# A change to a kernel

A Trainium2 kernel in raw Bass. Each change is traced through the code before it is run; then its result is given, and at the end why.

## The inputs

From the reference program:

~~~python
kernel_name = 'mk_decoder_preln_d1_seqx_r8_5eba38'
~~~

The reference program's inputs, by name, type and shape:

~~~text
x: float32 [2, 256, 512]
ctx_4096: float32 [2, 512, 512]
L0_attn_norm_w: float32 [512]
L0_attn_in_proj_w: float32 [18560, 512]
L0_attn_conv_w: float32 [10240, 4]
L0_attn_conv_b: float32 [10240]
L0_attn_dt_bias: float32 [128]
L0_attn_A_log: float32 [128]
L0_attn_Dp: float32 [128]
L0_attn_gnorm_w: float32 [8192]
L0_attn_out_proj_w: float32 [512, 8192]
L0_xattn_x1_scale: float32 [1]
L0_xattn_x1_zp: float32 [1]
L0_xattn_x2_scale: float32 [1]
L0_xattn_x2_zp: float32 [1]
L0_ffn_W: float32 [512, 512]
L0_ffn_b: float32 [512]
L0_ffn_A: float32 [512, 32]
L0_ffn_Bmat: float32 [32, 512]
L0_ffn_LiMEs: float32 [8, 32]
~~~

## The kernel

This version passes the check below. Parts that the changes do not touch are left out, as marked.

~~~python
import concourse.bass as bass
from concourse import mybir
from contextlib import ExitStack
D = 512
B, S = 2, 256
T = B * S
P = 128
TT = T // P
KT = D // P
HEADS, HD, GROUPS = 128, 64, 8
INNER = HEADS * HD
PAIRS = INNER // P
PPG = PAIRS // GROUPS
TAPS = 4
W_IN = 2 * KT * P
W_ALL = W_IN + D
N_PAR = 8
W_ROW = W_ALL + N_PAR
BC_W = 2 * KT * P
BC_ROW = BC_W + 2 * (TAPS + 1)
CTX = 512
EXPERTS, RANK = 8, 32
GATE = RANK + EXPERTS
MJ = S + P
EPS, EPS_RMS, EPS_G = 1e-5, 1e-5, 1e-5
CENTRE = 128.0
ROUND = 1.5 * 2.0 ** 23
OUT_SCALE = 16.0 / RANK
WARM_UP = 40
# ... lines 30 to 32 left out
def build(nc, x_d, ctx_d, wdt_d, dtpar_d, normw_d, wmain_d, wbc_d, quant_d, wffn_d, ffnb_d,
          gate_d, bmat_d, limes_d, limest_d, out_d):
    f32, f32r, bf16 = mybir.dt.float32, mybir.dt.float32r, mybir.dt.bfloat16
    ALU, ACT, AX = mybir.AluOpType, mybir.ActivationFunctionType, mybir.AxisListType
    ds = bass.ds
    with ExitStack() as ctx:
        def sb(name, shape, dt=f32):
            return ctx.enter_context(nc.sbuf_tensor(name, shape, dt))
        def sem(name):
            return ctx.enter_context(nc.semaphore(name))
        cs_dram = nc.dram_tensor("cs_rows", [HEADS, T], f32).ap()
        acc = sb("acc", [P, TT, D])
# ... lines 45 to 51 left out
        wout_hi = sb("wout_hi", [P, 4, D], f32r)
        wout_lo = sb("wout_lo", [P, 4, D], f32r)
        bc_raw = sb("bc_raw", [P, BC_ROW])
# ... lines 55 to 61 left out
        conv_bc = sb("conv_bc", [P, T])
# ... lines 63 to 68 left out
        y_hi = sb("y_hi", [P, 2, T], f32r)
        y_lo = sb("y_lo", [P, 2, T], f32r)
        sq = sb("sq", [P, 2, T])
        sqacc = sb("sqacc", [P, T])
        ms = sb("ms", [P, TT])
        rstd = sb("rstd", [P, TT])
        ident = sb("ident", [P, P])
        causal = sb("causal", [P, MJ])
        ones = sb("ones", [P, 1])
        onesb = sb("onesb", [P, P], bf16)
        half_neg = sb("half_neg", [P, TT])
        dtpar = sb("dtpar", [P, 2])
        negA = sb("negA", [P, 1])
        normw = sb("normw", [P, KT])
        stats = sb("stats", [P, TT, 6])
# ... lines 84 to 90 stand in the diff
        wffn_hi = sb("wffn_hi", [P, 2 * D], f32r)
        wffn_lo = sb("wffn_lo", [P, 2 * D], f32r)
        gate_raw = sb("gate_raw", [P, KT, GATE])
        gate_hi = sb("gate_hi", [P, KT, GATE], f32r)
# ... lines 95 to 105 stand in the diff
        rows = csx[:].rearrange("p r b h m -> p (r b h m)").rearrange("p (n t) -> p n t", t=T)
        wdt = rows[:, 0, :]
        residual = (yg[:, 0, :], yg[:, 1, :], sq[:, 0, :], sq[:, 1, :])
        wdt_hi, wdt_lo = y_hi[:, 0, :], y_lo[:, 0, :]
        dtT, csT = rows[:, 3, :], rows[:, 4, :]
        tmpA, tmpB, tmpC, onesT = rows[:, 1, :], rows[:, 2, :], rows[:, 5, :], v[:]
        qscaled, ctxsum = rows[:, 0:TT, :], rows[:, TT:TT + B, :]
        qT = hidT[:].rearrange("p r t -> p (r t)").bitcast(bf16).rearrange("p (t d) -> p t d", t=TT)
        qround = gate[:].rearrange("p r t -> p (r t)").bitcast(bf16).rearrange("p (t d) -> p t d", t=TT)
        identb = sb("identb", [P, P], bf16)
# ... lines 116 to 122 stand in the diff
        def ctxq(n):
            return ctx_raw[:, n - 1, :].bitcast(bf16)[:, 0:D] if n else ctx_first[:]
        def wffn(k, lower):
            if k < 2:
                return (wbc_lo if lower else wbc_hi)[:, k * D:(k + 1) * D]
            return (wffn_lo if lower else wffn_hi)[:, (k - 2) * D:(k - 1) * D]
        ps_out = ctx.enter_context(nc.psum_tensor("ps_out", [P, TT, D], f32))
        ps_h = ctx.enter_context(nc.psum_tensor("ps_h", [P, T], f32))
        ps_z = ctx.enter_context(nc.psum_tensor("ps_z", [P, T], f32))
        ps_y = ctx.enter_context(nc.psum_tensor("ps_y", [P, T], f32))
        ps_t = ctx.enter_context(nc.psum_tensor("ps_t", [P, T], f32))
        work = (ps_h, ps_z, ps_y, ps_t)
        x_in = [sem(f"x_in{t}") for t in range(TT)]
        wdt_in, pre_in, qpar_in, ctx_in = sem("wdt_in"), sem("pre_in"), sem("qpar_in"), sem("ctx_in")
        cs_out = sem("cs_out")
        w_in = [sem(f"w_in{i}") for i in range(4)]
        csx_in = [sem(f"csx_in{i}") for i in range(2)]
        bc_in, ffn_in, bmat_in, stored = sem("bc_in"), sem("ffn_in"), sem("bmat_in"), sem("stored")
        pre_dve, pre_act, pre_pool, pre_pe = sem("pre_dve"), sem("pre_act"), sem("pre_pool"), sem("pre_pe")
        pe_hid, pe_gate, pe_bc, pe_cb = sem("pe_hid"), sem("pe_gate"), sem("pe_bc"), sem("pe_cb")
        pe_tr, pe_y, pe_out, pe_ss = sem("pe_tr"), sem("pe_y"), sem("pe_out"), sem("pe_ss")
        act_tap, act_hid, act_gate = sem("act_tap"), sem("act_hid"), sem("act_gate")
        act_tapbc, act_bc, act_exp = sem("act_tapbc"), sem("act_bc"), sem("act_exp")
        act_yhi, act_sq = sem("act_yhi"), sem("act_sq")
        dve_conv, dve_convbc, dve_hiddt = sem("dve_conv"), sem("dve_convbc"), sem("dve_hiddt")
        low_win, low_wout, low_wbc, dve_cb = sem("low_win"), sem("low_wout"), sem("low_wbc"), sem("dve_cb")
        dve_m, dve_v, dve_yg, dve_ylo = sem("dve_m"), sem("dve_v"), sem("dve_yg"), sem("dve_ylo")
        dve_ms, dve_acc = sem("dve_ms"), sem("dve_acc")
        pool_win, pool_wout, pool_wbc = sem("pool_win"), sem("pool_wout"), sem("pool_wbc")
# ... lines 152 to 165 stand in the diff
                slot(eng, k, 0, k, True, False)
            with eng.Fori(1, GROUPS - 1) as g:
                for k in range(PPG):
                    slot(eng, PPG * g + k, g, k, False, False)
            for k in range(PPG):
                slot(eng, PPG * (GROUPS - 1) + k, GROUPS - 1, k, False, True)
        block = ctx.enter_context(nc.Block())
        @block.sync
        def _(eng):
            for t in range(TT):
                eng.dma_start(acc[:, t, :], x_d[t // 2, (t % 2) * P:(t % 2 + 1) * P, :]).then_inc(x_in[t], 16)
# ... lines 177 to 179 left out
            eng.dma_start(bc_raw[:], wbc_d[0]).then_inc(bc_in, 16)
# ... lines 181 to 222 left out
        def _(eng):
# ... lines 224 to 283 left out
            def slot(eng, s, g, k, first, last):
# ... lines 285 to 306 left out
                if k == 4:
                    eng.tensor_scalar(wbc_hi[:], bc_raw[:, 0:BC_W], 1.0, 0.0, ALU.mult, ALU.add).then_inc(pool_wbc, 1)
                    lower_bc(g + 2)
                sum_squares(s, g, k, first)
                if k == 1 and not first:
                    eng.wait_ge(dve_ms, g)
                    eng.tensor_tensor(rstd[:], ms[:], half_neg[:], ALU.pow).then_inc(pool_rstd, 1)
            def sum_squares(s, g, k, first):
                if k == 1 or (first and k == 0):
                    return
                eng.wait_ge(act_sq, s)
                if k == 2:
                    if late(g):
                        eng.wait_ge(pe_ss, g)
                    eng.tensor_tensor(sqacc[:], sq[:, 0, :], sq[:, 1, :], ALU.add).then_inc(pool_sq, 1)
                else:
# ... lines 323 to 363 stand in the diff
            eng.activation(wdt_hi, wdt, ACT.Copy).then_inc(pre_act, 1)
            eng.wait_ge(pre_in, 32)
            for k in range(KT):
                eng.wait_ge(pre_pe, k + 1)
                eng.activation(hT_hi[:, k, :], ps_out[:, k, :], ACT.Identity, scale=normw[:, k:k + 1]).then_inc(pre_act, 1)
            eng.wait_ge(pre_dve, DVE_ABS)
            eng.activation(tmpA, tmpA, ACT.Exp, scale=-1.0).then_inc(pre_act, 1)
            eng.activation(negA[:], dtpar[:, 1:2], ACT.Exp).then_inc(pre_act, 1)
            def tap_bc(which, g, bank, out):
                base = BC_W + which * (TAPS + 1)
# ... lines 374 to 376 left out
                eng.activation(out, bank[:], ACT.Identity, bias=bc_raw[:, base + TAPS:base + TAPS + 1],
                               scale=bc_raw[:, base + TAPS - 1:base + TAPS]).then_inc(act_tapbc, 1)
# ... lines 379 to 383 left out
            def tap(s, g, k):
# ... lines 385 to 389 left out
                eng.activation(conv[:], ps_h[:], ACT.Identity, bias=w_raw[:, r4, W_ALL + 4:W_ALL + 5],
                               scale=w_raw[:, r4, W_ALL + 3:W_ALL + 4]).then_inc(act_tap, 1)
# ... lines 392 to 426 left out
            def decays(s, k):
# ... lines 428 to 432 left out
                for b in range(B):
                    for h in range(2):
                        for t, lo, n in ((2 * b, 0, S), (2 * b + 1, S, P)):
                            done = eng.activation(decay[:, r2, b, h, lo:lo + n], csx[:, r2, b, h, lo:lo + n],
                                                  ACT.Exp, bias=cs_own[:, r2, t, h:h + 1])
                done.then_inc(act_exp, 1)
            def hidden(s, k):
                eng.wait_ge(dve_conv, 3 * s + 3)
# ... lines 441 to 443 left out
            def gates(s, k):
                eng.wait_ge(pe_gate, s + 1)
                if late(s - 1):
                    eng.wait_ge(dve_yg, s - 1)
                eng.activation(gate[:, k % 2, :], ps_z[:], ACT.Silu).then_inc(act_gate, 1)
# ... lines 449 to 455 stand in the diff
                q2, q4 = (k - 1) % 2, (k - 1) % 4
                eng.wait_ge(dve_yg, s)
                if late(s - 2):
                    eng.wait_ge(pe_out, s - 2)
                eng.activation(y_hi[:, q2, :], yg[:, q2, :], ACT.Copy,
                               scale=w_raw[:, q4, W_ALL + 6:W_ALL + 7]).then_inc(act_yhi, 1)
                if not (first and k < 3):
                    gs, ks = (g, k - 3) if k >= 3 else (g - 1, k - 3 + PPG)
# ... lines 464 to 532 stand in the diff
        @block.vector
        def _(eng):
            n_pre = [0]
            def pre(ins):
                n_pre[0] += 1
                ins.then_inc(pre_dve, 1)
            for t in range(TT):
                eng.wait_ge(x_in[t], 16)
                pre(eng.bn_stats(stats[:, t, :], acc[:, t, :]))
# ... lines 542 to 604 left out
            def slot(eng, s, g, k, first, last):
# ... lines 606 to 634 left out
                eng.tensor_tensor(decay[:, r2], decay[:, r2], cbm[:].unsqueeze(2).broadcast_to([P, B, 2, MJ]),
                                  ALU.mult).then_inc(dve_m, 1)
# ... lines 637 to 644 left out
            def conv_hidden(s, k):
                eng.wait_ge(act_tap, s + 1)
                convolve(conv[:], ps_h[:], w_raw[:, k % 4, W_ALL:W_ALL + TAPS], dve_conv, 3 * s)
            def constants():
                eng.wait_ge(qpar_in, 16)
                for n in range(2):
                    eng.reciprocal(qinv[:, n:n + 1], qpar[:, 2 * n:2 * n + 1]).then_inc(dve_half, 1)
# ... lines 652 to 660 stand in the diff
                eng.tensor_scalar(x, x, 0.0, 255.0, ALU.max, ALU.min).then_inc(dve_ctx, 1)
                eng.wait_ge(dve_ctx, 2 * k + 1)
                eng.tensor_scalar(ctxq(k), x, ROUND, -(ROUND + CENTRE), ALU.add, ALU.add).then_inc(dve_ctx, 1)
            def scale_hidden(s, k):
# ... lines 665 to 668 left out
                own = dt_tok[:, :, ds(2 * (s - 1), 2)].unsqueeze(3).broadcast_to([P, TT, 2, HD])
                eng.tensor_tensor(hid_dt[:, q2].rearrange("p t (h c) -> p t h c", h=2),
                                  ps_t[:].rearrange("p (t h c) -> p t h c", t=TT, h=2), own,
                                  ALU.mult).then_inc(dve_hiddt, 1)
# ... lines 673 to 685 left out
            def lower_y(s, k):
                q2, q4 = (k - 1) % 2, (k - 1) % 4
                eng.wait_ge(act_yhi, s)
                eng.scalar_tensor_tensor(out=y_lo[:, q2, :], in0=yg[:, q2, :],
                                         scalar=w_raw[:, q4, W_ALL + 6:W_ALL + 7],
                                         in1=y_hi[:, q2, :].bitcast(f32), op0=ALU.mult,
                                         op1=ALU.subtract).then_inc(dve_ylo, 1)
            def mean_squares(g):
                eng.wait_ge(pe_ss, g + 1)
                eng.tensor_scalar(ms[:], ps_t[:, 0:TT], 1.0 / (INNER // GROUPS), EPS_G, ALU.mult,
                                  ALU.add).then_inc(dve_ms, 1)
            def add_group(g):
                eng.wait_ge(pool_rstd, g + 1)
                eng.wait_ge(pe_out, PPG * (g + 1))
                for t in range(TT):
                    add_tile(t)
            def add_tile(t):
                eng.scalar_tensor_tensor(out=acc[:, t, :], in0=ps_out[:, t, :], scalar=rstd[:, t:t + 1],
                                         in1=acc[:, t, :], op0=ALU.mult, op1=ALU.add).then_inc(dve_acc, 1)
            slots(eng, slot)
# ... lines 706 to 776 stand in the diff
                n_mix[0] += 1
                ins.then_inc(mix_dve, 1)
# ... lines 779 to 823 stand in the diff
            eng.wait_ge(mix_act, 2)
            mix(eng.tensor_scalar(sg, sg, 1.0, None, ALU.add))
            settle()
            mix(eng.reciprocal(sg, sg))
# ... lines 828 to 842 stand in the diff
            eng.wait_ge(mix_act, 4)
            mix(eng.tensor_tensor(zst[2 * RANK:3 * RANK, :], zp, zst[0:RANK, :].bitcast(f32), ALU.subtract))
# ... lines 845 to 851 stand in the diff
            def tr(out, src, n=P):
                return nc.tensor.transpose(out, src, ident[:n, :n])
            def keep_up(bank, n):
                for _ in range(n):
                    mm(bank[:, 0:P], identb[:], identb[:], start=True, stop=True)
            eng.wait_ge(pre_pool, 9)
            keep_up(ps_t, WARM_UP)
# ... lines 859 to 892 left out
            def slot(eng, s, g, k, first, last):
# ... lines 894 to 929 left out
                for t in range(TT):
                    done = tr(ps_t[:, t * P:(t + 1) * P], hidT[:, r2, t * P:(t + 1) * P])
# ... lines 932 to 938 left out
            def scan_heads(s, k):
# ... lines 940 to 944 left out
                for b in range(B):
                    for src, lo, n in ((2 * b, 0, S), (2 * b + 1, S, P)):
                        for h in range(2):
                            done = mm(ps_y[h * HD:(h + 1) * HD, (b + 1) * S - n:(b + 1) * S],
# ... lines 949 to 951 left out
            def project_out(s, g, k):
                pair, q2, q4 = (k - 2) % PPG, (k - 2) % 2, (k - 2) % 4
                eng.wait_ge(dve_ylo, s - 1)
                for t in range(TT):
                    if k == 2 and late(TT * g):
                        eng.wait_ge(dve_acc, TT * (g - 1) + t + 1)
                    for n, (y, w) in enumerate(((y_hi, wout_hi), (y_hi, wout_lo), (y_lo, wout_hi))):
                        done = mm(ps_out[:, t, :], y[:, q2, t * P:(t + 1) * P], w[:, q4, :],
                                  start=pair == 0 and n == 0, stop=pair == PPG - 1 and n == 2)
                done.then_inc(pe_out, 1)
            def sum_channels(g):
                eng.wait_ge(pool_sq, (PPG - 1) * (g + 1))
                for t in range(TT):
                    done = mm(ps_t[:, t:t + 1], sqacc[:, t * P:(t + 1) * P], ones[:], start=True, stop=True)
                done.then_inc(pe_ss, 1)
            slots(eng, slot)
# ... lines 968 to 986 stand in the diff
                done.then_inc(c_mm, 1)
            def products(out, lower, upper, t, passes=(0, 1, 2)):
                for n in passes:
                    x, part = ((xT_hi, upper), (xT_hi, lower), (xT_lo, upper))[n]
                    for k in range(KT):
                        mm(out, x[:, t, k * P:(k + 1) * P], part(k), start=n == 0 and k == 0,
                           stop=n == 2 and k == KT - 1)
            def turn_rounded(t):
                eng.wait_ge(q_round, t + 1)
                eng.wait_ge(dve_acc, TT * (GROUPS - 1) + t + 1)
                bank = ps_out[:, t, :].bitcast(bf16)
                for k in range(KT):
# ... lines 999 to 1012 stand in the diff
            def gate_columns(t):
                eng.wait_ge(n_lo, t + 1)
                eng.wait_ge(gate_low, 1)
                n = 0
                for w, x in ((gate_hi, xT_hi), (gate_hi, xT_lo), (gate_lo, xT_hi)):
                    for k in range(KT):
                        done = mm(ps_out[0:GATE, t, 0:P], w[:, k, :], x[:, t, k * P:(k + 1) * P], start=n == 0,
                                  stop=n == 3 * KT - 1)
                        n += 1
# ... lines 1022 to 1038 stand in the diff
            gate_columns(0)
# ... lines 1040 to 1070 stand in the diff
            eng.wait_ge(bst_done, 2)
            for t in range(TT):
                mm(work[t][:], zst[:, t * P:(t + 1) * P], bst, start=False, stop=True,
                   skip_group_check=True).then_inc(d_mm, 1)
DVE_VAR = 2 * TT + 2
DVE_H = DVE_VAR + 1 + TT
DVE_HT = DVE_H + KT
DVE_R = DVE_HT + TT + 1
DVE_V = DVE_R + 1
DVE_ABS = DVE_V + 1
DVE_ONEP = DVE_ABS + 1
DVE_CS = DVE_ONEP + 4 + B
# ... lines 1083 to 1091 stand in the diff
    import numpy as np
    a = {k: np.asarray(x) for k, x in i.items()}
    def by_width(w):
        return w.T.reshape(KT, P, -1).transpose(1, 0, 2)
    win, conv_w, conv_b = a["L0_attn_in_proj_w"], a["L0_attn_conv_w"], a["L0_attn_conv_b"]
    gates, hidden = win[:INNER], win[INNER:2 * INNER]
    gn = GROUPS * P
    rows_b, rows_c = win[2 * INNER:2 * INNER + gn], win[2 * INNER + gn:2 * INNER + 2 * gn]
    rows_dt = win[2 * INNER + 2 * gn:]
    wout = a["L0_attn_out_proj_w"].T
# ... lines 1102 to 1149 left out
~~~

## The check

Each version is built for the chip and then run in the instruction-level simulator with its race detector on. The run must end, and the outputs must be finite and agree with the reference within bounds. A version can fail by a data race, a semaphore race, a deadlock, NaN or inf, wrong values, a read of memory that it has not written, or a refusal by the build. The simulator fills memory that was never written with NaN and refuses most reads of bytes that still belong to an earlier tile.

## Change 1, to the kernel above

~~~diff
--- before.py
+++ after.py
@@ -84,7 +84,9 @@
         mv = sb("mv", [P, TT, 2])
         qpar = sb("qpar", [P, 4])
         qinv = sb("qinv", [P, 2])
-        qcon = sb("qcon", [P, 4])
+        qcon = sb("qcon", [P, 6])
+        unround = sb("unround", [P, 1])
+        onesf = sb("onesf", [2, P])
         rowsum = sb("rowsum", [P, TT])
         ctx_raw = sb("ctx_raw", [P, B * CTX // P, D])
         ctx_first = sb("ctx_first", [P, D], bf16)
@@ -95,11 +97,11 @@
         gate_lo = sb("gate_lo", [P, KT, GATE], f32r)
         lnv = sb("lnv", [P, 2, TT])
         lnr = sb("lnr", [P, 2, TT])
+        shiftq = sb("shiftq", [P, TT])
         biasb = sb("biasb", [P, D])
-        odd = sb("odd", [P, 1])
         limes = sb("limes", [EXPERTS, RANK])
         limesT = sb("limesT", [RANK, EXPERTS])
-        ffn_small = sb("ffn_small", [P, 9, TT, EXPERTS])
+        ffn_small = sb("ffn_small", [P, 9, B, EXPERTS])
         ffn_one = sb("ffn_one", [P, 8, TT])
         normed = decay[:].rearrange("p r b h m -> p (r b h m)")[:, 0:TT * D].rearrange("p (t d) -> p t d", t=TT)
         hnorm = w_raw[:, 2:4].rearrange("p r w -> p (r w)")[:, 0:TT * D].rearrange("p (t d) -> p t d", t=TT)
@@ -116,7 +118,7 @@
         xT_hi, xT_lo = wout_hi, wout_lo
         zh = v[0:GATE, :]
         zp = conv[0:RANK, :]
-        wT = conv_bc[0:EXPERTS, :]
+        wT = conv_bc[0:EXPERTS, 0:T // 2]
         bmat = sqacc[0:RANK, :]
         zst = y_hi[0:3 * RANK, 0, :]
         bst = y_lo[0:3 * RANK, 0, :]
@@ -152,14 +154,15 @@
         pool_own, pool_sel = sem("pool_own"), sem("pool_sel")
         pool_sq, pool_rstd = sem("pool_sq"), sem("pool_rstd")
         act_ctx, dve_ctx, dve_half = sem("act_ctx"), sem("dve_ctx"), sem("dve_half")
-        c_mm, c_sum, r_sum, r_add = sem("c_mm"), sem("c_sum"), sem("r_sum"), sem("r_add")
+        c_mm, c_sum, r_sum, out_tile = sem("c_mm"), sem("c_sum"), sem("r_sum"), sem("out_tile")
         bst_done, bstlo_done, gate_split, gate_low = sem("bst_done"), sem("bstlo_done"), sem("gate_split"), sem("gate_low")
+        ffn_split, ffn_low = sem("ffn_split"), sem("ffn_low")
         ln_step, ln_var, ln_root, ln_out = sem("ln_step"), sem("ln_var"), sem("ln_root"), sem("ln_out")
-        q_scaled, q_step, q_round = sem("q_scaled"), sem("q_step"), sem("q_round")
-        q_tr, q_copy, x_shift = sem("q_tr"), sem("q_copy"), sem("x_shift")
+        q_shift, q_scaled, q_whole, q_round = sem("q_shift"), sem("q_scaled"), sem("q_whole"), sem("q_round")
+        q_tr, q_copy = sem("q_tr"), sem("q_copy")
         x_mm, x_add, n_tr, n_hi, n_lo = sem("x_mm"), sem("x_add"), sem("n_tr"), sem("n_hi"), sem("n_lo")
         g_mm, g_copy, bias_add = sem("g_mm"), sem("g_copy"), sem("bias_add")
-        mix_dve, mix_act, mix_pool, mix_pe = sem("mix_dve"), sem("mix_act"), sem("mix_pool"), sem("mix_pe")
+        mix_dve, mix_act, mix_pe = sem("mix_dve"), sem("mix_act"), sem("mix_pe")
         d_mm, y_done, h_turned = sem("d_mm"), sem("y_done"), sem("h_turned")
         def slots(eng, slot):
             for k in range(PPG):
@@ -323,41 +326,22 @@
                     eng.wait_ge(pool_sq, (PPG - 1) * g + k - 2 if k else (PPG - 1) * (g - 1) + PPG - 2)
                     eng.tensor_tensor(sqacc[:], sqacc[:], sq[:, (k - 1) % 2, :], ALU.add).then_inc(pool_sq, 1)
             slots(eng, slot)
-            eng.wait_ge(bc_in, 16 * (GROUPS + 2))
-            eng.tensor_scalar(wffn_hi[:], bc_raw[:, 0:BC_W], 1.0, 0.0, ALU.mult, ALU.add).then_inc(pool_wbc, 1)
             eng.wait_ge(dve_ms, GROUPS)
-            eng.tensor_tensor(rstd[:], ms[:], half_neg[:], ALU.pow).then_inc(pool_rstd, 1)
+            eng.tensor_tensor(rstd[:, 0:1], ms[:, 0:1], half_neg[:, 0:1], ALU.pow).then_inc(pool_rstd, 1)
+            eng.tensor_tensor(rstd[:, 1:TT], ms[:, 1:TT], half_neg[:, 1:TT], ALU.pow).then_inc(pool_rstd, 1)
             def root(r, t):
                 eng.wait_ge(ln_var, TT * r + t + 1)
                 eng.tensor_tensor(lnr[:, r, t:t + 1], lnv[:, r, t:t + 1], half_neg[:, 0:1],
                                   ALU.pow).then_inc(ln_root, 1)
-            def shift(t):
-                eng.wait_ge(c_sum, 2)
-                eng.wait_ge(r_add, t + 1)
-                eng.tensor_tensor(qscaled[:, t, :], qscaled[:, t, :], ctxsum[:, t // 2, :], ALU.add).then_inc(x_shift, 1)
             def add_bias(t):
                 eng.wait_ge(ffn_in, 64)
-                eng.wait_ge(ln_out, TT + t + 1)
+                eng.wait_ge(ln_out, t + 1)
                 eng.tensor_tensor(acc[:, t, :], acc[:, t, :], biasb[:], ALU.add).then_inc(bias_add, 1)
-            for t in range(TT):
-                root(0, t)
-            eng.wait_ge(pool_wbc, GROUPS + 2)
-            eng.tensor_tensor(wffn_lo[:], bc_raw[:, 0:BC_W], wffn_hi[:].bitcast(f32), ALU.subtract).then_inc(low_wbc, 1)
-            eng.wait_ge(gate_split, 1)
-            eng.tensor_tensor(gate_lo[:], gate_raw[:], gate_hi[:].bitcast(f32), ALU.subtract).then_inc(gate_low, 1)
-            shift(0)
-            shift(1)
-            root(1, 0)
-            shift(2)
-            root(1, 1)
-            shift(3)
-            root(1, 2)
-            root(1, 3)
+            for r in range(2):
+                for t in range(TT):
+                    root(r, t)
             for t in range(TT):
                 add_bias(t)
-            eng.wait_ge(mix_dve, MIX_ABS)
-            eng.partition_all_reduce(ffn_one[:, 1, 0:2], ffn_one[:, 0, 0:2], P,
-                                     bass.bass_isa.ReduceOp.max).then_inc(mix_pool, 1)
         @block.scalar
         def _(eng):
             eng.wait_ge(wdt_in, 16)
@@ -449,7 +433,7 @@
             def scale_context(k):
                 if k == 0:
                     eng.wait_ge(ctx_in, 16)
-                    eng.wait_ge(dve_half, 6)
+                    eng.wait_ge(dve_half, 10)
                 eng.activation(ctx_raw[:, k, :], ctx_raw[:, k, :], ACT.Identity, bias=qpar[:, 3:4],
                                scale=qinv[:, 1:2]).then_inc(act_ctx, 1)
             def finish_y(s, g, k, first):
@@ -464,69 +448,76 @@
                     eng.wait_ge(pool_sq, (PPG - 1) * gs + max(ks, 1))
                 eng.activation(sq[:, q2, :], yg[:, q2, :], ACT.Square).then_inc(act_sq, 1)
             slots(eng, slot)
-            finish_y(PAIRS, GROUPS, 0, False)
+            eng.wait_ge(bc_in, 16 * (GROUPS + 2))
+            eng.activation(wffn_hi[:], bc_raw[:, 0:BC_W], ACT.Copy).then_inc(ffn_split, 1)
             eng.wait_ge(ffn_in, 64)
             eng.activation(gate_hi[:], gate_raw[:], ACT.Copy).then_inc(gate_split, 1)
+            finish_y(PAIRS, GROUPS, 0, False)
             def column_sums(b):
                 eng.wait_ge(c_mm, b + 1)
                 eng.wait_ge(act_exp, PAIRS)
-                eng.activation(ctxsum[:, b, :], work[2 + b][:], ACT.Identity, bias=qcon[:, 3:4],
-                               scale=qcon[:, 0:1]).then_inc(c_sum, 1)
-            def shifted(t):
-                eng.wait_ge(x_mm, t + 1)
-                eng.activation(rowsum[:, t:t + 1], ps_out[:, t, D // 2:D // 2 + 1], ACT.Copy,
-                               scale=qcon[:, 1:2]).then_inc(r_sum, 1)
-                eng.wait_ge(r_sum, t + 1)
-                eng.wait_ge(q_round, t + 1)
-                eng.activation(qscaled[:, t, :], work[t][:], ACT.Identity, bias=rowsum[:, t:t + 1]).then_inc(r_add, 1)
+                eng.activation(ctxsum[0:1, b, :], work[2 + b][0:1, :], ACT.Identity, bias=qcon[0:1, 3:4],
+                               scale=qcon[0:1, 0:1]).then_inc(c_sum, 1)
             def scaled(t):
-                eng.wait_ge(ln_out, t + 1)
+                eng.wait_ge(q_shift, t + 1)
                 eng.wait_ge(act_exp, PAIRS)
-                eng.activation(qscaled[:, t, :], normed[:, t, :], ACT.Identity, bias=qpar[:, 1:2],
-                               scale=qinv[:, 0:1]).then_inc(q_scaled, 1)
+                eng.activation(qscaled[:, t, :], acc[:, t, :], ACT.Relu, bias=shiftq[:, t:t + 1],
+                               scale=lnr[:, 0, t:t + 1]).then_inc(q_scaled, 1)
+            def centred(t):
+                eng.wait_ge(q_whole, t + 1)
+                eng.wait_ge(dve_yg, PAIRS)
+                eng.activation(qround[:, t, :], qscaled[:, t, :], ACT.Identity, bias=unround[:]).then_inc(q_round, 1)
             def q_turned(t):
                 eng.wait_ge(q_tr, t + 1)
                 eng.wait_ge(dve_v, PAIRS)
                 eng.activation(qT[:, t, :], ps_out[:, t, :].bitcast(bf16)[:, 0:D], ACT.Copy).then_inc(q_copy, 1)
+            def row_sums(t):
+                eng.wait_ge(x_mm, t + 1)
+                eng.activation(rowsum[:, t:t + 1], ps_out[:, t, D // 2:D // 2 + 1], ACT.Copy,
+                               scale=qcon[:, 5:6]).then_inc(r_sum, 1)
             def n_upper(t):
                 eng.wait_ge(n_tr, t + 1)
                 eng.activation(xT_hi[:, t, :], ps_out[:, t, :], ACT.Copy).then_inc(n_hi, 1)
+            def gate_copy(t):
+                eng.wait_ge(g_mm, t + 1)
+                eng.activation(zh[:, t * P:(t + 1) * P], ps_out[0:GATE, t, 0:P], ACT.Copy).then_inc(g_copy, 1)
             column_sums(0)
             column_sums(1)
             scaled(0)
             scaled(1)
+            centred(0)
             q_turned(0)
             scaled(2)
+            centred(1)
             q_turned(1)
-            shifted(0)
+            row_sums(0)
             scaled(3)
+            centred(2)
             q_turned(2)
-            shifted(1)
+            row_sums(1)
+            centred(3)
             q_turned(3)
-            shifted(2)
-            shifted(3)
+            row_sums(2)
             n_upper(0)
+            row_sums(3)
             n_upper(1)
-            eng.wait_ge(bmat_in, 16)
-            eng.wait_ge(dve_ylo, PAIRS)
-            eng.wait_ge(pe_out, PAIRS)
-            eng.activation(bst[0:RANK, :], bmat, ACT.Copy).then_inc(bst_done, 1)
-            eng.activation(bst[2 * RANK:3 * RANK, :], bmat, ACT.Copy).then_inc(bst_done, 1)
-            def gate_copy(t):
-                eng.wait_ge(g_mm, t + 1)
-                eng.activation(zh[:, t * P:(t + 1) * P], ps_out[0:GATE, t, 0:P], ACT.Copy).then_inc(g_copy, 1)
             gate_copy(0)
             n_upper(2)
             gate_copy(1)
             n_upper(3)
             gate_copy(2)
             gate_copy(3)
+            eng.wait_ge(bmat_in, 16)
+            eng.wait_ge(dve_ylo, PAIRS)
+            eng.wait_ge(out_tile, TT)
+            eng.activation(bst[0:RANK, :], bmat, ACT.Copy).then_inc(bst_done, 1)
+            eng.activation(bst[2 * RANK:3 * RANK, :], bmat, ACT.Copy).then_inc(bst_done, 1)
             eng.wait_ge(mix_dve, MIX_LOGITS)
             eng.activation(ffn_small[:, 3], ffn_small[:, 2], ACT.Exp).then_inc(mix_act, 1)
             eng.wait_ge(mix_dve, MIX_THRESH)
             eng.activation(ffn_small[:, 6], ffn_small[:, 5], ACT.Exp, scale=-2.0).then_inc(mix_act, 1)
-            eng.wait_ge(mix_pe, 2)
-            eng.activation(wT, ps_out[0:EXPERTS, 1, :], ACT.Copy).then_inc(mix_act, 1)
+            eng.wait_ge(mix_pe, 4)
+            eng.activation(wT, ps_out[0:EXPERTS, 1, 0:T // 2], ACT.Copy).then_inc(mix_act, 1)
             eng.wait_ge(mix_dve, MIX_ZP)
             eng.activation(zst[0:RANK, :], zp, ACT.Copy).then_inc(mix_act, 1)
             eng.activation(zst[RANK:2 * RANK, :], zp, ACT.Copy).then_inc(mix_act, 1)
@@ -652,9 +643,13 @@
                     eng.tensor_scalar(qcon[:, n:n + 1], qpar[:, 2 * n + 1:2 * n + 2], -1.0, CENTRE, ALU.mult,
                                       ALU.add).then_inc(dve_half, 1)
                 eng.tensor_tensor(qcon[:, 2:3], qpar[:, 0:1], qpar[:, 2:3], ALU.mult).then_inc(dve_half, 1)
-                eng.wait_ge(dve_half, 5)
+                eng.tensor_tensor(qcon[:, 4:5], qpar[:, 0:1], qpar[:, 0:1], ALU.mult).then_inc(dve_half, 1)
+                eng.memset(unround[:], -(ROUND + CENTRE)).then_inc(dve_half, 1)
+                eng.memset(onesf[:], 1.0).then_inc(dve_half, 1)
+                eng.wait_ge(dve_half, 8)
                 eng.tensor_scalar(qcon[:, 3:4], qcon[:, 0:1], qcon[:, 1:2], float(CTX), ALU.mult,
                                   ALU.mult).then_inc(dve_half, 1)
+                eng.tensor_tensor(qcon[:, 5:6], qcon[:, 1:2], qcon[:, 2:3], ALU.mult).then_inc(dve_half, 1)
             def quantise_context(k):
                 x = ctx_raw[:, k, :]
                 eng.wait_ge(act_ctx, k + 1)
@@ -706,71 +701,81 @@
             scale_hidden(PAIRS, 0)
             combine(PAIRS, 0)
             lower_y(PAIRS, 0)
+            eng.wait_ge(ffn_split, 1)
+            eng.tensor_tensor(wffn_lo[:], bc_raw[:, 0:BC_W], wffn_hi[:].bitcast(f32), ALU.subtract).then_inc(ffn_low, 1)
             eng.wait_ge(pe_ss, GROUPS)
-            eng.tensor_reduce(ms[:], ps_t[:, 0:2 * TT].rearrange("p (n t) -> p t n", t=TT), AX.X, ALU.add).then_inc(dve_half, 1)
-            eng.wait_ge(dve_half, 7)
+            eng.tensor_reduce(ms[:], ps_h[:, 0:2 * TT].rearrange("p (n t) -> p t n", t=TT), AX.X, ALU.add).then_inc(dve_half, 1)
+            eng.wait_ge(dve_half, 11)
             eng.tensor_scalar(ms[:], ms[:], 1.0 / (INNER // GROUPS), EPS_G, ALU.mult, ALU.add).then_inc(dve_ms, 1)
-            eng.tensor_reduce(odd[:], ident[:].rearrange("p (n two) -> p n two", two=2)[:, :, 1], AX.X,
-                              ALU.add).then_inc(dve_half, 1)
-            eng.wait_ge(pool_rstd, GROUPS)
-            eng.wait_ge(pe_out, PAIRS)
-            def variance(r, t):
+            eng.wait_ge(gate_split, 1)
+            eng.tensor_tensor(gate_lo[:], gate_raw[:], gate_hi[:].bitcast(f32), ALU.subtract).then_inc(gate_low, 1)
+            def last_group(t):
+                eng.wait_ge(out_tile, t + 1)
+                eng.wait_ge(pool_rstd, GROUPS + min(t, 1))
+                add_tile(t)
+                eng.wait_ge(dve_acc, TT * (GROUPS - 1) + t + 1)
+            def moments(r, t):
                 eng.bn_stats(stats[:, t, :], acc[:, t, :]).then_inc(ln_step, 1)
+            def spread(r, t):
                 eng.wait_ge(ln_step, 2 * (TT * r + t) + 1)
                 eng.bn_aggr(mv[:, t, :], stats[:, t, :]).then_inc(ln_step, 1)
                 eng.wait_ge(ln_step, 2 * (TT * r + t) + 2)
-                eng.tensor_scalar(lnv[:, r, t:t + 1], mv[:, t, 1:2], EPS, None, ALU.add).then_inc(ln_var, 1)
-            def norm(r, t):
-                eng.wait_ge(ln_root, TT * r + t + 1)
-                if r:
-                    eng.wait_ge(q_scaled, t + 1)
-                eng.tensor_scalar(normed[:, t, :], acc[:, t, :], mv[:, t, 0:1], lnr[:, r, t:t + 1],
-                                  ALU.subtract, ALU.mult).then_inc(ln_out, 1)
-            def last_group(t):
-                add_tile(t)
-                eng.wait_ge(dve_acc, TT * (GROUPS - 1) + t + 1)
-                variance(0, t)
-            def quantise(t):
+                eng.tensor_scalar(lnv[:, r, t:t + 1], mv[:, t, 1:2], EPS, None if r else qcon[:, 4:5], ALU.add,
+                                  *(() if r else (ALU.mult,))).then_inc(ln_var, 1)
+            def offset(t):
+                eng.wait_ge(ln_root, t + 1)
+                eng.scalar_tensor_tensor(out=shiftq[:, t:t + 1], in0=mv[:, t, 0:1], scalar=lnr[:, 0, t:t + 1],
+                                         in1=qpar[:, 1:2], op0=ALU.mult, op1=ALU.subtract,
+                                         reverse1=True).then_inc(q_shift, 1)
+            def whole(t):
                 eng.wait_ge(q_scaled, t + 1)
-                eng.tensor_scalar(qscaled[:, t, :], qscaled[:, t, :], 0.0, 255.0, ALU.max, ALU.min).then_inc(q_step, 1)
-                eng.wait_ge(q_step, t + 1)
-                eng.tensor_scalar(qround[:, t, :], qscaled[:, t, :], ROUND, -(ROUND + CENTRE), ALU.add,
-                                  ALU.add).then_inc(q_round, 1)
+                eng.tensor_scalar(qscaled[:, t, :], qscaled[:, t, :], 255.0, ROUND, ALU.min, ALU.add).then_inc(q_whole, 1)
             def cross(t):
-                eng.wait_ge(x_shift, t + 1)
-                eng.scalar_tensor_tensor(out=acc[:, t, :], in0=qscaled[:, t, :], scalar=qcon[:, 2:3],
+                eng.wait_ge(x_mm, t + 1)
+                eng.scalar_tensor_tensor(out=acc[:, t, :], in0=work[t][:], scalar=qcon[:, 2:3],
                                          in1=acc[:, t, :], op0=ALU.mult, op1=ALU.add).then_inc(x_add, 1)
                 eng.wait_ge(x_add, t + 1)
-                variance(1, t)
+                moments(1, t)
+                spread(1, t)
+            def norm(t):
+                eng.wait_ge(ln_root, TT + t + 1)
+                eng.tensor_scalar(normed[:, t, :], acc[:, t, :], mv[:, t, 0:1], lnr[:, 1, t:t + 1],
+                                  ALU.subtract, ALU.mult).then_inc(ln_out, 1)
             def n_lower(t):
                 eng.wait_ge(n_hi, t + 1)
                 eng.tensor_tensor(xT_lo[:, t, :], ps_out[:, t, :], xT_hi[:, t, :].bitcast(f32),
                                   ALU.subtract).then_inc(n_lo, 1)
             last_group(0)
+            moments(0, 0)
+            spread(0, 0)
             last_group(1)
-            norm(0, 0)
+            moments(0, 1)
+            offset(0)
+            spread(0, 1)
             last_group(2)
-            norm(0, 1)
-            quantise(0)
+            moments(0, 2)
+            offset(1)
+            spread(0, 2)
+            whole(0)
             last_group(3)
-            norm(0, 2)
-            quantise(1)
-            norm(0, 3)
-            quantise(2)
-            quantise(3)
+            moments(0, 3)
+            offset(2)
+            spread(0, 3)
+            whole(1)
+            offset(3)
+            whole(2)
             cross(0)
+            whole(3)
             cross(1)
-            norm(1, 0)
+            norm(0)
             cross(2)
-            norm(1, 1)
+            norm(1)
             n_lower(0)
             cross(3)
-            norm(1, 2)
+            norm(2)
             n_lower(1)
-            norm(1, 3)
+            norm(3)
             n_lower(2)
-            eng.wait_ge(bst_done, 1)
-            eng.tensor_tensor(bst[RANK:2 * RANK, :], bmat, bst[0:RANK, :].bitcast(f32), ALU.subtract).then_inc(bstlo_done, 1)
             n_lower(3)
             n_mix = [0]
             def mix(ins):
@@ -779,45 +784,41 @@
             def settle():
                 eng.wait_ge(mix_dve, n_mix[0])
             hs, dl, lg, ex, pr, df, sg, wt, ab = (ffn_small[:, i] for i in range(9))
-            wide = [P, TT, EXPERTS]
+            wide = [P, B, EXPERTS]
+            turned_h = ps_out[:, 2, 0:B * EXPERTS].rearrange("p (t e) -> p t e", t=B)
+            turned_d = ps_out[:, 3, 0:B * EXPERTS].rearrange("p (t e) -> p t e", t=B)
+            eng.wait_ge(h_turned, 1)
+            mix(eng.tensor_tensor(hs, turned_h, biasb[:, 0:EXPERTS].unsqueeze(1).broadcast_to(wide), ALU.add))
             eng.wait_ge(mix_pe, 1)
-            eng.wait_ge(h_turned, 1)
-            mix(eng.tensor_tensor(hs, ps_out[:, 2, 0:TT * EXPERTS].rearrange("p (t e) -> p t e", t=TT),
-                                  biasb[:, 0:EXPERTS].unsqueeze(1).broadcast_to(wide), ALU.add))
-            mix(eng.tensor_copy(dl, ps_out[:, 3, 0:TT * EXPERTS].rearrange("p (t e) -> p t e", t=TT)))
-            settle()
-            for n, src in enumerate((hs, dl)):
-                mix(eng.scalar_tensor_tensor(out=(ab, wt)[n], in0=src, scalar=-1.0, in1=src, op0=ALU.mult, op1=ALU.max))
-            settle()
-            for n in range(2):
-                mix(eng.tensor_reduce(ffn_one[:, 2, n:n + 1], (ab, wt)[n], AX.XY, ALU.max))
-            settle()
-            eng.wait_ge(dve_half, 8)
-            mix(eng.tensor_scalar(ffn_one[:, 0, 0:2], ffn_one[:, 2, 0:2], odd[:], None, ALU.mult))
+            mix(eng.tensor_reduce(ffn_one[:, 0, 1:2], turned_d, AX.XY, ALU.max, apply_absolute_value=True))
+            settle()
+            mix(eng.tensor_reduce(ffn_one[:, 0, 0:1], hs, AX.XY, ALU.max, apply_absolute_value=True))
             assert n_mix[0] == MIX_ABS
-            eng.wait_ge(mix_pool, 1)
-            mix(eng.tensor_scalar(ffn_one[:, 3, 0:2], ffn_one[:, 1, 0:2], 1e-6, None, ALU.max))
-            settle()
-            mix(eng.reciprocal(ffn_one[:, 4, 0:2], ffn_one[:, 3, 0:2]))
-            settle()
-            mix(eng.tensor_scalar(hs, hs, ffn_one[:, 4, 0:1], 0.5, ALU.mult, ALU.mult))
-            mix(eng.tensor_scalar(dl, dl, ffn_one[:, 4, 1:2], 0.5, ALU.mult, ALU.mult))
-            settle()
-            mix(eng.tensor_tensor(hs, hs, dl, ALU.add))
-            settle()
-            mix(eng.tensor_reduce(ffn_one[:, 5, :], hs, AX.X, ALU.max))
-            settle()
-            mix(eng.tensor_tensor(lg, hs, ffn_one[:, 5, :].unsqueeze(2).broadcast_to(wide), ALU.subtract))
+            eng.wait_ge(mix_pe, 2)
+            mix(eng.tensor_reduce(ffn_one[0:2, 1, 0:1], ps_out[0:2, 2, D // 2:D // 2 + P], AX.X, ALU.max))
+            settle()
+            mix(eng.tensor_scalar(ffn_one[0:2, 2, 0:1], ffn_one[0:2, 1, 0:1], 1e-6, 2.0, ALU.max, ALU.mult))
+            settle()
+            mix(eng.reciprocal(ffn_one[0:2, 3, 0:1], ffn_one[0:2, 2, 0:1]))
+            settle()
+            mix(eng.tensor_scalar(ffn_one[0:2, 4, 0:2], ident[0:2, 0:2], ffn_one[0:2, 3, 0:1], None, ALU.mult))
+            assert n_mix[0] == MIX_SCALES
+            eng.wait_ge(mix_pe, 3)
+            mix(eng.tensor_copy(ffn_one[:, 5, 0:2], ps_out[:, 3, D // 2:D // 2 + 2]))
+            settle()
+            mix(eng.tensor_scalar(dl, turned_d, ffn_one[:, 5, 1:2], None, ALU.mult))
+            settle()
+            mix(eng.scalar_tensor_tensor(out=lg, in0=hs, scalar=ffn_one[:, 5, 0:1], in1=dl, op0=ALU.mult, op1=ALU.add))
             assert n_mix[0] == MIX_LOGITS
             eng.wait_ge(mix_act, 1)
-            mix(eng.tensor_reduce(ffn_one[:, 6, :], ex, AX.X, ALU.add))
-            settle()
-            mix(eng.reciprocal(ffn_one[:, 7, :], ffn_one[:, 6, :]))
-            settle()
-            mix(eng.tensor_tensor(pr, ex, ffn_one[:, 7, :].unsqueeze(2).broadcast_to(wide), ALU.mult))
-            settle()
-            for t in range(TT):
-                mix(eng.max(ab[:, t, :], pr[:, t, :]))
+            mix(eng.tensor_reduce(ffn_one[:, 6, 0:B], ex, AX.X, ALU.add))
+            settle()
+            mix(eng.reciprocal(ffn_one[:, 7, 0:B], ffn_one[:, 6, 0:B]))
+            settle()
+            mix(eng.tensor_tensor(pr, ex, ffn_one[:, 7, 0:B].unsqueeze(2).broadcast_to(wide), ALU.mult))
+            settle()
+            for b in range(B):
+                mix(eng.max(ab[:, b, :], pr[:, b, :]))
             settle()
             mix(eng.tensor_tensor(df, pr, ab[:, :, 1:2].broadcast_to(wide), ALU.subtract))
             assert n_mix[0] == MIX_THRESH
@@ -828,15 +829,17 @@
             settle()
             mix(eng.tensor_tensor(wt, pr, sg, ALU.mult))
             settle()
-            mix(eng.tensor_reduce(ffn_one[:, 5, :], wt, AX.X, ALU.add))
-            settle()
-            mix(eng.tensor_scalar(ffn_one[:, 5, :], ffn_one[:, 5, :], 1e-9, None, ALU.add))
-            settle()
-            mix(eng.reciprocal(ffn_one[:, 6, :], ffn_one[:, 5, :]))
-            settle()
-            mix(eng.tensor_tensor(wt, wt, ffn_one[:, 6, :].unsqueeze(2).broadcast_to(wide), ALU.mult))
+            mix(eng.tensor_reduce(ffn_one[:, 6, 0:B], wt, AX.X, ALU.add))
+            settle()
+            mix(eng.tensor_scalar(ffn_one[:, 7, 0:B], ffn_one[:, 6, 0:B], 1e-9, None, ALU.add))
+            settle()
+            mix(eng.reciprocal(ffn_one[:, 6, 0:B], ffn_one[:, 7, 0:B]))
+            settle()
+            mix(eng.tensor_tensor(wt, wt, ffn_one[:, 6, 0:B].unsqueeze(2).broadcast_to(wide), ALU.mult))
             assert n_mix[0] == MIX_WT
-            eng.wait_ge(mix_pe, 3)
+            eng.wait_ge(bst_done, 1)
+            eng.tensor_tensor(bst[RANK:2 * RANK, :], bmat, bst[0:RANK, :].bitcast(f32), ALU.subtract).then_inc(bstlo_done, 1)
+            eng.wait_ge(mix_pe, 5)
             mix(eng.scalar_tensor_tensor(out=zp, in0=zh[0:RANK, :], scalar=OUT_SCALE, in1=ps_out[0:RANK, 0, :],
                                          op0=ALU.mult, op1=ALU.mult))
             assert n_mix[0] == MIX_ZP
@@ -845,7 +848,9 @@
             for t in range(TT):
                 eng.wait_ge(d_mm, t + 1)
                 eng.wait_ge(bias_add, t + 1)
-                eng.tensor_tensor(acc[:, t, :], acc[:, t, :], work[t][:], ALU.add).then_inc(y_done, 1)
+                eng.wait_ge(r_sum, t + 1)
+                eng.scalar_tensor_tensor(out=acc[:, t, :], in0=acc[:, t, :], scalar=rowsum[:, t:t + 1], in1=work[t][:],
+                                         op0=ALU.add, op1=ALU.add).then_inc(y_done, 1)
         @block.tensor
         def _(eng):
             mm = nc.tensor.matmul
@@ -968,19 +973,25 @@
             scan_heads(PAIRS, 0)
             project_out(PAIRS, GROUPS, 0)
             eng.wait_ge(pool_sq, (PPG - 1) * GROUPS - 1)
-            eng.wait_ge(dve_hiddt, PAIRS)
-            for t in range(TT):
-                mm(ps_t[:, t:t + 1], sqacc[:, t * P:(t + 1) * P], ones[:], start=True, stop=True)
-            eng.wait_ge(low_wout, PAIRS)
-            project_out(PAIRS + 1, GROUPS, 1)
+            eng.wait_ge(dve_conv, 3 * PAIRS)
+            for t in range(TT):
+                mm(ps_h[:, t:t + 1], sqacc[:, t * P:(t + 1) * P], ones[:], start=True, stop=True)
             eng.wait_ge(act_sq, PAIRS)
             for t in range(TT):
-                done = mm(ps_t[:, TT + t:TT + t + 1], sq[:, (PAIRS - 1) % 2, t * P:(t + 1) * P], ones[:],
+                done = mm(ps_h[:, TT + t:TT + t + 1], sq[:, (PAIRS - 1) % 2, t * P:(t + 1) * P], ones[:],
                           start=True, stop=True)
             done.then_inc(pe_ss, 1)
+            eng.wait_ge(low_wout, PAIRS)
+            eng.wait_ge(dve_ylo, PAIRS)
+            last2, last4 = (PAIRS - 1) % 2, (PAIRS - 1) % 4
+            for t in range(TT):
+                mm(ps_out[:, t, :], y_hi[:, last2, t * P:(t + 1) * P], wout_hi[:, last4, :], start=False, stop=False)
+                mm(ps_out[:, t, :], y_hi[:, last2, t * P:(t + 1) * P], wout_lo[:, last4, :], start=False, stop=False)
+                mm(ps_out[:, t, :], y_lo[:, last2, t * P:(t + 1) * P], wout_hi[:, last4, :], start=False,
+                   stop=True).then_inc(out_tile, 1)
             eng.wait_ge(dve_ctx, 2 * PPG)
             eng.wait_ge(dve_v, PAIRS)
-            eng.wait_ge(dve_ms, GROUPS)
+            eng.wait_ge(dve_hiddt, PAIRS)
             for b in range(B):
                 for k in range(KT):
                     done = mm(work[2 + b][:], onesb[:], ctxq(b * KT + k), start=k == 0, stop=k == KT - 1)
@@ -999,14 +1010,16 @@
                     done = nc.tensor.transpose(bank[:, k * P:(k + 1) * P], qround[:, t, k * P:(k + 1) * P], identb[:])
                 done.then_inc(q_tr, 1)
             def cross(t):
+                mm(work[t][:], onesf[0:1, :], ctxsum[0:1, t // 2, :], start=True, stop=False)
                 eng.wait_ge(q_copy, t + 1)
                 for k in range(KT):
                     turned = qT[:, t, k * P:(k + 1) * P]
-                    mm(work[t][:], turned, ctxq(t // 2 * KT + k), start=k == 0, stop=k == KT - 1)
+                    mm(work[t][:], turned, ctxq(t // 2 * KT + k), start=False, stop=k == KT - 1)
                     done = mm(ps_out[:, t, D // 2:D // 2 + 1], turned, onesb[:, 0:1], start=k == 0, stop=k == KT - 1)
                 done.then_inc(x_mm, 1)
             def turn_normed(t):
-                eng.wait_ge(ln_out, TT + t + 1)
+                eng.wait_ge(ln_out, t + 1)
+                eng.wait_ge(r_sum, t + 1)
                 for k in range(KT):
                     done = tr(ps_out[:, t, k * P:(k + 1) * P], normed[:, t, k * P:(k + 1) * P])
                 done.then_inc(n_tr, 1)
@@ -1022,17 +1035,18 @@
                 done.then_inc(g_mm, 1)
             def ffn(t, passes=(0, 1, 2)):
                 eng.wait_ge(x_add, t + 1)
-                eng.wait_ge(low_wbc, GROUPS + 2)
+                eng.wait_ge(ffn_low, 1)
+                eng.wait_ge(low_wbc, GROUPS + 1)
                 products(work[t][:], lambda k: wffn(k, True), lambda k: wffn(k, False), t, passes)
-            keep_up(work[0], 2 * WARM_UP)
+            spare = work[3]
+            eng.wait_ge(c_sum, 2)
+            keep_up(spare, WARM_UP // 2)
             for t in range(TT):
                 turn_rounded(t)
-                if t >= 2:
-                    eng.wait_ge(c_sum, t - 1)
-                keep_up(work[t], WARM_UP // 5)
+                keep_up(spare, WARM_UP // 5)
                 cross(t)
-            eng.wait_ge(r_add, 1)
-            keep_up(work[0], WARM_UP // 3)
+                if t < TT - 1:
+                    keep_up(spare, WARM_UP // 5)
             turn_normed(0)
             keep_up(work[0], WARM_UP // 3)
             turn_normed(1)
@@ -1040,31 +1054,38 @@
             ffn(0, (0,))
             turn_normed(2)
             gate_columns(1)
+            ffn(0, (1,))
             turn_normed(3)
             gate_columns(2)
-            ffn(0, (1,))
+            ffn(0, (2,))
             gate_columns(3)
             eng.wait_ge(g_copy, TT)
-            for t in range(TT):
-                done = nc.tensor.transpose(ps_out[:, 2, t * EXPERTS:(t + 1) * EXPERTS], zh[RANK:GATE, t * P:(t + 1) * P],
+            anchors = zh[:].rearrange("r (b a two) -> r b a two", b=B, two=2)[:, :, :, 1]
+            for b in range(B):
+                done = nc.tensor.transpose(ps_out[:, 2, b * EXPERTS:(b + 1) * EXPERTS], anchors[RANK:GATE, b, :],
                                            ident[RANK:GATE, RANK:GATE])
             done.then_inc(h_turned, 1)
-            for t in range(TT):
-                done = mm(ps_out[:, 3, t * EXPERTS:(t + 1) * EXPERTS], zh[0:RANK, t * P:(t + 1) * P], limesT[:],
+            for b in range(B):
+                done = mm(ps_out[:, 3, b * EXPERTS:(b + 1) * EXPERTS], anchors[0:RANK, b, :], limesT[:],
                           start=True, stop=True)
             done.then_inc(mix_pe, 1)
-            ffn(0, (2,))
-            ffn(1)
-            ffn(2)
-            ffn(3, (0,))
+            ffn(1, (0,))
+            eng.wait_ge(mix_dve, MIX_ABS)
+            tr(ps_out[0:2, 2, D // 2:D // 2 + P], ffn_one[:, 0, 0:2]).then_inc(mix_pe, 1)
+            ffn(1, (1,))
+            eng.wait_ge(mix_dve, MIX_SCALES)
+            mm(ps_out[:, 3, D // 2:D // 2 + 2], onesf[:], ffn_one[0:2, 4, 0:2], start=True, stop=True).then_inc(mix_pe, 1)
+            ffn(1, (2,))
+            ffn(2, (0, 1))
             eng.wait_ge(mix_dve, MIX_WT)
-            for t in range(TT):
-                done = tr(ps_out[0:EXPERTS, 1, t * P:(t + 1) * P], ffn_small[:, 7, t, :])
+            for b in range(B):
+                done = tr(ps_out[0:EXPERTS, 1, b * P:(b + 1) * P], ffn_small[:, 7, b, :])
             done.then_inc(mix_pe, 1)
+            ffn(2, (2,))
             eng.wait_ge(mix_act, 3)
-            anchors = wT.rearrange("e (a two) -> e a two", two=2)[:, :, 1:2].broadcast_to([EXPERTS, T // 2, 2])
-            mm(ps_out[0:RANK, 0, :], limes[:], anchors, start=True, stop=True).then_inc(mix_pe, 1)
-            ffn(3, (1, 2))
+            mm(ps_out[0:RANK, 0, :], limes[:], wT.unsqueeze(2).broadcast_to([EXPERTS, T // 2, 2]), start=True,
+               stop=True).then_inc(mix_pe, 1)
+            ffn(3)
             eng.wait_ge(mix_dve, MIX_ZP + 1)
             eng.wait_ge(mix_act, 5)
             eng.wait_ge(bstlo_done, 1)
@@ -1083,9 +1104,10 @@
 PE_DT = KT + 1
 PE_TOK = PE_DT + 2
 ACT_TOK = KT + 6
-MIX_ABS = 7
-MIX_LOGITS = MIX_ABS + 7
-MIX_THRESH = MIX_LOGITS + 3 + TT + 1
+MIX_ABS = 3
+MIX_SCALES = MIX_ABS + 4
+MIX_LOGITS = MIX_SCALES + 3
+MIX_THRESH = MIX_LOGITS + 3 + B + 1
 MIX_WT = MIX_THRESH + 7
 MIX_ZP = MIX_WT + 1
 def lay_out(i):
~~~

### Trace

1. The hunks in order.
   - Buffers: `qcon` widened to 6 columns; `unround`, `onesf` [2,P] and `shiftq` added; `odd` dropped; `ffn_small` halved to B; `wT` cut to 256 columns.
   - Semaphores: new `out_tile`, `ffn_split`, `ffn_low`, `q_shift`, `q_whole`; `r_add`, `x_shift`, `q_step`, `mix_pool` removed.
   - Pool: `wffn` split, `gate_lo`, `shift` and the all-reduce leave; the last `rstd` is split in two.
   - ScalarE: `wffn_hi`, `gate_hi` before the last `finish_y`; `scaled` (Relu on `acc`), `centred`, `row_sums`; `bst` later.
   - VectorE: constants, `ms` read from `ps_h`, new quantise path, router on odd tokens only, `rowsum` added at the end.
   - TensorE: last sums in `ps_h`, last projection per tile with `out_tile`, K=1 matmul in `cross`, `keep_up` on `work[3]`, router matmuls.
   - Constants `MIX_*`. Space: about 540 bytes are added and about 580 freed per partition, so it does not grow.

2. `dve_half`: two reciprocals, two `tensor_scalar`, then three `tensor_tensor`/`memset` steps beyond the `qcon[:, 2:3]` product: 2+2+1+3 = 8, and `wait_ge(dve_half, 8)` agrees. Two more give 10, which `scale_context` awaits; the `ms` reduce gives 11, awaited next. `unround` and `qcon[:, 5:6]` are thus ordered before ScalarE reads them. Is `onesf` written before TensorE reads it? TensorE waits `dve_ctx, 2 * PPG`, whose increments follow `act_ctx`, which follows `dve_half` 10. Closed.

3. `low_wbc` and `pool_wbc`: the old final Pool pair waited `pool_wbc` 10 and raised `low_wbc` to 10. Without it both end at 9, and `ffn` waits `GROUPS + 1` = 9 plus `ffn_low` 1. `wffn_lo` on VectorE waits `ffn_split`. ScalarE now waits `bc_in` 160 and `ffn_in` 64 before `finish_y(PAIRS)`. Could these loads sit behind one that needs `pe_ss` GROUPS, which needs that `finish_y`? The sync queue's tail is left out; nothing printed shows it. This is a residual risk.

4. `pe_out` now ends at 63, as `project_out(PAIRS + 1)` is gone. The printed waits for `PAIRS` in VectorE and ScalarE are both removed; `finish_y` at s=64 waits 62. The replacement uses `last2`=1 and `last4`=3, equal to (1-2)%2 and (1-2)%4. `start=False` continues pair 6's open group, and the third matmul of each tile increments `out_tile`. `low_wout` and `dve_ylo` waits remain. Closed.

5. `ps_h` sums: TensorE waits `dve_conv` 192, so the hidden convolution, which itself follows `act_tap`, has finished with the bank. VectorE reduces eight columns after `pe_ss` 8. The next write to `ps_h` is `cross(0)`, after `turn_rounded(0)` has waited `dve_acc` 29, which follows the `rstd` made from this reduce. Column sums write `work[2]` and `work[3]`: `dve_ylo` 64 follows the last combine, and `dve_hiddt` 64 follows the last printed read of `ps_t` by `scale_hidden`; `mean_squares` is earlier there. `spare` is written only after `c_sum` 2.

6. `pool_rstd`: seven inside the groups, then 8 for column 0 and 9 for the rest. `last_group(0)` waits 8 and t≥1 waits 9. Good.

7. Quantise arithmetic: `lnv` = (var+EPS)·s², its power -0.5 gives 1/(s·std). `shiftq` with `reverse1=True` reads as zero point minus mean·`lnr`; were the reverse flag to act otherwise, values would be wrong, but the name fits. Relu is the lower clamp, `min 255` the upper, adding ROUND rounds, and the bias -(12582912+128) is exact in fp32. Zero results of Relu are harmless. `qround` aliases `gate`; `centred` waits `dve_yg` 64, so the combine is done with it.

8. Is dropping the row shift before the second norm legal? It is constant along a row, so mean subtraction cancels it, and variance does not change. `qcon[:, 5:6]` = `qcon1·qcon2`, and the last step adds `rowsum` to `acc` after `r_sum`. The column term enters PSUM from `onesf[0:1]` and `ctxsum[0:1]`, both fp32; `start=True` there clears the bank's bits, and the bf16 matmuls then accumulate, which by the Trainium skill's PSUM page is per-element fp32 addition. The sum is multiplied by `qcon2` as before.

9. Could the new interleaving deadlock? VectorE: `offset(0)`, `offset(1)`, `whole(0)` (needs `scaled(0)`, which needs `q_shift` 1). ScalarE: `scaled(0)`, `scaled(1)`, `centred(0)`, `q_turned(0)`, then `scaled(2)` needs `offset(2)`, which VectorE reaches after `whole(0)`. `whole(2)` needs `scaled(2)`; `cross(0)` needs `x_mm` 1, which needs `q_copy` 1. `whole(3)` needs `scaled(3)`, behind `row_sums(0)`, which needs only `x_mm` 1. `centred(3)` needs `whole(3)`; then `q_turned(3)` and TensorE's `cross(3)`. `n_upper(0)` needs `turn_normed(0)`: `ln_out` 1 and `r_sum` 1. `turn_normed(3)` needs `r_sum` 4, which precedes `n_upper(1)` on ScalarE. No cycle.

10. `ln_step`: each `moments` is followed by its `spread` before the next: 1,2 then 3,4; for r=1, t=0 the waits are 9 and 10. Pool's eight `root` calls follow that order of `ln_var`. `acc` is read by `scaled(t)` and rewritten by `cross(t)` only after the chain `q_scaled`→`q_whole`→`q_round`→`q_copy`→`x_mm`.

11. `ps_out` bank t: `row_sums` reads column 256 and `turn_normed` waits `r_sum`. `gate_columns(t)` waits `n_lo`, so VectorE has left the bank. `keep_up(work[0])` comes after `ln_out` 1, hence after `cross(0)` read it. No collision appears.

12. Router: anchors select token 256b+2a+1; the transposes give [128,8] per batch. Counts: 3 = `MIX_ABS`; the maximum, clamp, reciprocal and diagonal reach 7 = `MIX_SCALES`; three more reach 10; reduce, reciprocal, product, two maxima, `df` reach 16; seven more reach 23 = `MIX_WT`; `zp` is 24. `mix_pe` goes 1 (deltas), 2 (maxima), 3 (scales), 4 (`wT`), 5 (`limes`), matching the waits 1, 2, 3, 4, 5.

13. Bank 2 is rewritten at columns 256 to 383 after `MIX_ABS`, when `hs` has left it; bank 3's scale columns come after `MIX_SCALES`, and `turned_d` keeps its data since starting clears bits, not data. The `onesf` [2,P] by 2×2 diagonal spreads 1/(2·max) to all partitions. Logits lie in [-1,1], so the missing max subtraction is safe. The `wT` broadcast maps 256 anchors to 512 tokens in token order.

14. `bst` waits: `out_tile` 4 stands in for `pe_out`, and TensorE issues matmuls that complete in order, so slot 0 of `y_lo` is free. `bstlo_done` is raised before `zp`; its wait `bst_done` 1 needs only `bmat_in`, whose load is left out. `biasb` and `limesT` are covered through `gate_split`, which follows `ffn_in` 64. Final waits `d_mm`, `bias_add`, `r_sum` order the last sum.

15. Weighing: no printed line yields a fault. The riskiest new access is `cross` writing `work[t]` before `q_copy`; `eng.wait_ge(c_sum, 2)` and the `turn_rounded` waits close it. What remains is the unseen order of loads on the sync queue and the new keyword arguments. The forecast is a pass.

Verdict before the run: it passes the check (chance of passing: 82 in 100).

### Result

The version passed the check. It also gave the right result on a Trainium2 chip.

## Why change 1 passed

A near version failed with a data race:

~~~text
PsumBankConflict: PSUM bank conflict (core 0): Activation READ(ps_out) and the earlier PE WRITE(ps_out) both use PSUM bank 3, partitions 0-31, and nothing orders them: the earlier instruction is PE instruction #3561 and engine Activation is only synchronized with PE instructions through #3548.
Prior Instruction I-4652 :  PE Matmult out=[dt.float32@ps_out_set+1536:[[2048, 128], [1, 128]]] in=[dt.bfloat16@identb_set:[[128, 128], [1, 128]], dt.bfloat16@identb_set:[[128, 128], [1, 128]]] start_tensor_calc=True stop_tensor_calc=True tile_size=(128, 128) tile_position=(0, 0) 
[cut]
~~~

From that version to this one:

~~~diff
--- before.py
+++ after.py
@@ -705,5 +705,7 @@
             eng.tensor_tensor(wffn_lo[:], bc_raw[:, 0:BC_W], wffn_hi[:].bitcast(f32), ALU.subtract).then_inc(ffn_low, 1)
             eng.wait_ge(pe_ss, GROUPS)
-            eng.tensor_scalar(ms[:], ps_h[:, 0:TT], 1.0 / (INNER // GROUPS), EPS_G, ALU.mult, ALU.add).then_inc(dve_ms, 1)
+            eng.tensor_reduce(ms[:], ps_h[:, 0:2 * TT].rearrange("p (n t) -> p t n", t=TT), AX.X, ALU.add).then_inc(dve_half, 1)
+            eng.wait_ge(dve_half, 11)
+            eng.tensor_scalar(ms[:], ms[:], 1.0 / (INNER // GROUPS), EPS_G, ALU.mult, ALU.add).then_inc(dve_ms, 1)
             eng.wait_ge(gate_split, 1)
             eng.tensor_tensor(gate_lo[:], gate_raw[:], gate_hi[:].bitcast(f32), ALU.subtract).then_inc(gate_low, 1)
@@ -974,9 +976,9 @@
             eng.wait_ge(dve_conv, 3 * PAIRS)
             for t in range(TT):
-                mm(ps_h[:, t:t + 1], sqacc[:, t * P:(t + 1) * P], ones[:], start=True, stop=False, skip_group_check=True)
+                mm(ps_h[:, t:t + 1], sqacc[:, t * P:(t + 1) * P], ones[:], start=True, stop=True)
             eng.wait_ge(act_sq, PAIRS)
             for t in range(TT):
-                done = mm(ps_h[:, t:t + 1], sq[:, (PAIRS - 1) % 2, t * P:(t + 1) * P], ones[:], start=False, stop=True,
-                          skip_group_check=True)
+                done = mm(ps_h[:, TT + t:TT + t + 1], sq[:, (PAIRS - 1) % 2, t * P:(t + 1) * P], ones[:],
+                          start=True, stop=True)
             done.then_inc(pe_ss, 1)
             eng.wait_ge(low_wout, PAIRS)
@@ -1047,5 +1049,5 @@
                     keep_up(spare, WARM_UP // 5)
             turn_normed(0)
-            keep_up(ps_out[:, 3, :], WARM_UP // 3)
+            keep_up(work[0], WARM_UP // 3)
             turn_normed(1)
             gate_columns(0)
~~~

The easiest place to break was PSUM bank 3 while ScalarE still had to read its row sum. ScalarE runs `row_sums(2)`, `n_upper(0)`, `row_sums(3)`; `n_upper(0)` waits only for `n_tr` 1, which the last transpose of `turn_normed(0)` raises.

The near version then issued `keep_up(ps_out[:, 3, :], WARM_UP // 3)`, 13 matmuls into bank 3. The message fits: ScalarE is synchronized through PE #3548, and #3561 is 13 later, writing `ps_out_set+1536`, which is bank 3. The reader is likely `row_sums(3)`; the message does not name it. Different columns do not help: by the PSUM page the conflict goes by bank × quadrant.

The passing line `keep_up(work[0], WARM_UP // 3)` writes `ps_h`. Its reader `cross(0)` on VectorE is done, because `turn_normed(0)` waited for `ln_out` 1 and that `norm(0)` depends on `x_add` 1. `turn_normed(3)` waits for `r_sum` 4 before it touches bank 3.

The near version also had a second flaw, whose effect no run shows. Its four `start=True` column sums clear each other's bits, so by the PSUM page the `start=False` sums overwrite columns 0 to 2 and add only to column 3. The passing version uses eight separate columns and adds them with `tensor_reduce`.

The trace in hindsight. The forecast was right. Step 11 decided it: the `r_sum` wait for the banks of `ps_out`, and `ln_out` 1 for `keep_up(work[0])`. It did not single out `row_sums(3)` standing behind `n_upper(0)`, the pair the near version exposes. Step 5 noted eight columns but not why they must be separate.

Step 14 is false where it says `bst_done` 1 "needs only `bmat_in`": ScalarE also waits for `dve_ylo` 64 and `out_tile` 4, and comes there after `gate_copy(3)`.

Step 3 rested on the left-out sync queue, and step 7 guessed the sense of `reverse1=True`. The simulator result settles both there, and the separate chip run gave the right result too.

To carry over. When filler matmuls are given a PSUM bank, check every pending reader of that whole bank on other engines, including one still queued behind another instruction's wait.
